# Second layernorm statistics moved from VectorE bn_stats/bn_aggr to accumulator outputs of the residual add and a ScalarE square pass

A Trainium2 kernel in raw Bass, reviewed for correctness before it was run.

## The reference

~~~python
import numpy as np
import jax
import jax.numpy as jnp
def _softmax(x, axis=-1):
    return jax.nn.softmax(x, axis=axis)
def _gelu(x):
    return jax.nn.gelu(x, approximate=True)
def _silu(x):
    return jax.nn.silu(x)
def _sigmoid(x):
    return jax.nn.sigmoid(x)
def _layernorm(x, axis=-1, eps=1e-05):
    m = jnp.mean(x, axis=axis, keepdims=True)
    v = jnp.var(x, axis=axis, keepdims=True)
    return (x - m) / jnp.sqrt(v + eps)
def _scatter_add(tgt, idx, src, axis=0):
    return tgt.at[idx].add(src)
def _segment_sum(src, seg, n):
    return jax.ops.segment_sum(src, seg, n)
kernel_name = 'mk_xattn_ffn_d1_seqx_r8_b4ca40'
def setup_inputs(seed: int=0):
    np.random.seed(seed)
    _w = jnp.asarray
    def _rec_inputs():
        import jax
        import jax.numpy as jnp
        _rk = jax.random.key(seed)
        x = 7.22e-05 + 1 * jax.random.normal(jax.random.fold_in(_rk, 1), (4, 256, 256), jnp.float32)
        _lenS = 256 - jax.random.randint(jax.random.fold_in(_rk, 7), (4,), 0, max(1, 256 // 4) + 1, jnp.int32)
        _lenS2 = 256 - jax.random.randint(jax.random.fold_in(_rk, 8), (4,), 0, max(1, 256 // 4) + 1, jnp.int32)
        _ctx_1024P = jax.random.normal(jax.random.fold_in(_rk, 11), (4, 16, 128), jnp.float32)
        _ctx_1024c = jax.random.dirichlet(jax.random.fold_in(_rk, 511), 0.3 * jnp.ones((16,), jnp.float32), (4, 256))
        _ctx_1024t = jnp.einsum('bsk,bkd->bsd', _ctx_1024c, _ctx_1024P)
        _ctx_1024t = _ctx_1024t * jax.lax.rsqrt(jnp.mean(jnp.square(_ctx_1024t)) + 1e-12) * 0.953939
        ctx_1024 = 2.81802e-05 + 1.00001 * (_ctx_1024t + 0.3 * jax.random.normal(jax.random.fold_in(_rk, 611), (4, 256, 128), jnp.float32))
        return (x, ctx_1024)
    x, ctx_1024 = _rec_inputs()
    def _L0_xattn_setup():
        import jax, jax.numpy as jnp
        import numpy as np
        key = jax.random.key(seed)
        ks = jax.random.split(key, 6)
        B, L, N, C, D = (8, 64, 256, 128, 128)
        return {'teacher_logits': jax.random.normal(ks[0], (B, L, N), dtype=jnp.float32), 'teacher_features': jax.random.normal(ks[1], (B, N, C), dtype=jnp.float32), 'Wq': jax.random.normal(ks[2], (D, C), dtype=jnp.float32) * (1.0 / np.sqrt(C)), 'bq': jnp.zeros((D,), dtype=jnp.float32), 'Wk': jax.random.normal(ks[3], (D, C), dtype=jnp.float32) * (1.0 / np.sqrt(C)), 'bk': jnp.zeros((D,), dtype=jnp.float32)}
    _L0_xattn_all = _L0_xattn_setup()
    _L0_xattn_in = {k: v for k, v in _L0_xattn_all.items() if k in ('Wq', 'bq', 'Wk', 'bk')}
    del _L0_xattn_all
    def _L0_ffn_setup():
        import jax, jax.numpy as jnp
        import numpy as np
        FP8_MAX = 448.0
        GLOBAL_DIV = 448.0 * 6.0
        def _fp8(x):
            return x.astype(jnp.float8_e4m3fn).astype(jnp.float32)
        def _reorder_quantize_x(x, idx):
            scale = jnp.max(jnp.abs(x)) / GLOBAL_DIV
            xr = (x / scale)[:, idx]
            scale_x = jnp.max(jnp.abs(xr), axis=1, keepdims=True) / FP8_MAX
            qx = _fp8(xr / scale_x)
            return (qx, scale_x, scale)
        def _qlinear(qx, scale_x, scale, W, idx, out_idx=None):
            Wr = W[:, idx]
            w_scale = jnp.max(jnp.abs(Wr), axis=1, keepdims=True) / FP8_MAX
            qw = _fp8(Wr / w_scale)
            y = qx * scale_x @ (qw * w_scale).T * scale
            if out_idx is not None:
                y = y[:, out_idx]
            return y
        key = jax.random.key(seed)
        ks = jax.random.split(key, 6)
        B, S, H, I = (2, 128, 256, 704)
        return {'x': jax.random.normal(ks[0], (B, S, H), jnp.float32), 'w_gate': jax.random.normal(ks[1], (I, H), jnp.float32) * 0.02, 'w_up': jax.random.normal(ks[2], (I, H), jnp.float32) * 0.02, 'w_down': jax.random.normal(ks[3], (H, I), jnp.float32) * 0.02, 'up_reorder_index': jax.random.permutation(ks[4], jnp.arange(H, dtype=jnp.int64)), 'down_reorder_index': jax.random.permutation(ks[5], jnp.arange(I, dtype=jnp.int64))}
    _L0_ffn_all = _L0_ffn_setup()
    _L0_ffn_in = {k: v for k, v in _L0_ffn_all.items() if k in ('w_gate', 'w_up', 'w_down', 'up_reorder_index', 'down_reorder_index')}
    del _L0_ffn_all
    return {'x': x, 'ctx_1024': ctx_1024, 'L0_xattn_Wq': _L0_xattn_in['Wq'], 'L0_xattn_bq': _L0_xattn_in['bq'], 'L0_xattn_Wk': _L0_xattn_in['Wk'], 'L0_xattn_bk': _L0_xattn_in['bk'], 'L0_ffn_w_gate': _L0_ffn_in['w_gate'], 'L0_ffn_w_up': _L0_ffn_in['w_up'], 'L0_ffn_w_down': _L0_ffn_in['w_down'], 'L0_ffn_up_reorder_index': _L0_ffn_in['up_reorder_index'], 'L0_ffn_down_reorder_index': _L0_ffn_in['down_reorder_index']}
def reference(x, ctx_1024, L0_xattn_Wq, L0_xattn_bq, L0_xattn_Wk, L0_xattn_bk, L0_ffn_w_gate, L0_ffn_w_up, L0_ffn_w_down, L0_ffn_up_reorder_index, L0_ffn_down_reorder_index):
    import jax
    import jax.numpy as jnp
    def _L0_xattn_ref(teacher_logits, teacher_features, Wq, bq, Wk, bk):
        import jax, jax.numpy as jnp
        import numpy as np
        query = jnp.einsum('bnc,dc->bnd', teacher_features, Wq) + bq
        key = jnp.einsum('bnc,dc->bnd', teacher_features, Wk) + bk
        energy = jnp.einsum('bnd,bmd->bnm', query, key)
        attention = jax.nn.softmax(energy, axis=-1)
        x_m = jnp.einsum('bln,bmn->blm', teacher_logits, attention)
        return x_m
    def _L0_ffn_ref(x, w_gate, w_up, w_down, up_reorder_index, down_reorder_index):
        import jax, jax.numpy as jnp
        import numpy as np
        FP8_MAX = 448.0
        GLOBAL_DIV = 448.0 * 6.0
        def _fp8(x):
            return x.astype(jnp.float8_e4m3fn).astype(jnp.float32)
        def _reorder_quantize_x(x, idx):
            scale = jnp.max(jnp.abs(x)) / GLOBAL_DIV
            xr = (x / scale)[:, idx]
            scale_x = jnp.max(jnp.abs(xr), axis=1, keepdims=True) / FP8_MAX
            qx = _fp8(xr / scale_x)
            return (qx, scale_x, scale)
        def _qlinear(qx, scale_x, scale, W, idx, out_idx=None):
            Wr = W[:, idx]
            w_scale = jnp.max(jnp.abs(Wr), axis=1, keepdims=True) / FP8_MAX
            qw = _fp8(Wr / w_scale)
            y = qx * scale_x @ (qw * w_scale).T * scale
            if out_idx is not None:
                y = y[:, out_idx]
            return y
        B, S, H = x.shape
        xf = x.reshape(B * S, H)
        qx, sx, sc = _reorder_quantize_x(xf, up_reorder_index)
        g = _qlinear(qx, sx, sc, w_gate, up_reorder_index, out_idx=down_reorder_index)
        u = _qlinear(qx, sx, sc, w_up, up_reorder_index, out_idx=down_reorder_index)
        t = jax.nn.silu(g) * u
        qt, st, sct = _reorder_quantize_x(t, down_reorder_index)
        y = _qlinear(qt, st, sct, w_down, down_reorder_index)
        return y.reshape(B, S, H)
    x = x + _L0_xattn_ref(_layernorm(x, axis=-1), ctx_1024, L0_xattn_Wq, L0_xattn_bq, L0_xattn_Wk, L0_xattn_bk)
    x = x + _L0_ffn_ref(_layernorm(x, axis=-1), L0_ffn_w_gate, L0_ffn_w_up, L0_ffn_w_down, L0_ffn_up_reorder_index, L0_ffn_down_reorder_index)
    return x
_drawn_inputs = setup_inputs
def setup_inputs(seed=0):
    import zlib
    import numpy as np
    out = dict(_drawn_inputs(seed))
    spreads = {'L0_xattn_bq': (0.0, 0.1), 'L0_xattn_bk': (0.0, 0.1)}
    factors = {}
    for name, (base, spread) in spreads.items():
        noise = np.random.default_rng([zlib.crc32(name.encode()), seed]).standard_normal(out[name].shape)
        drawn = base * np.exp(spread * noise) if base else spread * noise
        out[name] = jnp.asarray(drawn.astype(out[name].dtype))
    for name, factor in factors.items():
        out[name] = (out[name] * factor).astype(out[name].dtype)
    return out
~~~

## The kernel before

This version passed the check below.

Parts that the change does not touch are left out, as marked.

~~~python
from contextlib import ExitStack
import concourse.bass as bass
from concourse import mybir
P = 128
F32 = mybir.dt.float32
BF16 = mybir.dt.bfloat16
F32R = mybir.dt.float32r
U16 = mybir.dt.uint16
I32 = mybir.dt.int32
ALU = mybir.AluOpType
ACT = mybir.ActivationFunctionType
AX_X = mybir.AxisListType.X
FP8_MAX = 448.0
LN_EPS = 1e-5
GRID = 2.0 ** 20
LEAST = 1.5 * 2.0 ** -6
EXPONENT_BITS = 0x7F80
HALF_BIT = 0x0040
WARM_UP = 6
KEEP_BUSY = 2
def build(nc, x, x_t, ctx_t, wqk, w_gate_up, w_down, down_idx, out):
    B, L, N = x.shape
    C = ctx_t.shape[0]
    I = w_gate_up.shape[0]
    LT = L // P
    NC = N // P
    T = B * LT
    KC = -(-I // P)
    fresh = [min(P, I - P * k) for k in range(KC)]
    IH = I // 2
    HB = B // 2
    LAST = (T - 1) % 2
# ... lines 33 to 41 left out
    with ExitStack() as ctx:
        def sb(name, shape, dt=F32):
            return ctx.enter_context(nc.sbuf_tensor(name, shape, dt))
        def bank(name, banks=1):
            return ctx.enter_context(nc.psum_tensor(name, [P, banks, 512], F32))
        def sem(name):
            return ctx.enter_context(nc.semaphore(name))
        wqk_sb = sb("wqk_sb", [P, 2 * P + 2])
        ctx_sb = sb("ctx_sb", [P, B * N])
        x_sb = sb("x_sb", [P, B, LT, N])
        idx_sb = sb("idx_sb", [P, KC], I32)
        wup_sb = sb("wup_sb", [P, KC, 2, N])
        wdn_sb = sb("wdn_sb", [P, NC, I])
        ident = sb("ident", [P, P])
        identb = sb("identb", [P, P], BF16)
        minus_half = sb("minus_half", [P, HB * LT])
        warm_w = sb("warm_w", [P, P])
        zero = sb("zero", [P, 1])
        warm_exp = sb("warm_exp", [P, 1])
        warm_silu = sb("warm_silu", [P, 1])
        qT = sb("qT", [P, B * N])
        kT = sb("kT", [P, B * N])
        xT = sb("xT", [P, B, NC, L])
        neg_max = sb("neg_max", [P, B, 2])
        att = sb("att", [P, B, 2, N])
        z = sb("z", [P, B, 2])
        rz = sb("rz", [P, B, 2])
        spread_rz = sb("spread_rz", [P, B, 2, P])
        minus_mean = sb("minus_mean", [P, 1])
        attT = sb("attT", [P, B, NC, N])
        bn1 = sb("bn1", [P, T, 6])
        apart1 = sb("apart1", [P, T])
        both1 = sb("both1", [P, T])
        square1 = sb("square1", [P, T])
        ve1 = sb("ve1", [P, T])
        rstd1 = sb("rstd1", [P, T])
        x1 = sb("x1", [P, B, LT, N])
        bn2 = sb("bn2", [P, T, 6])
        mv2 = sb("mv2", [P, T, 2])
        ve2 = sb("ve2", [P, T])
        rstd2 = sb("rstd2", [P, T])
        xc2 = xT
        peak_x = sb("peak_x", [P, T])
        rec_x = sb("rec_x", [P, T])
        s_x = sb("s_x", [P, T])
        rowscale = sb("rowscale", [P, T])
        abs_x = sb("abs_x", [P, B, LT, N], BF16)
        grid_x = sb("grid_x", [P, B, LT, N], BF16)
        sum_x = sb("sum_x", [P, B, LT, N])
        q_x = sb("q_x", [P, B, LT, N], BF16)
        qxT = sb("qxT", [P, B, NC, L])
        peak_w = sb("peak_w", [P, KC, 2])
        rec_w = sb("rec_w", [P, KC, 2])
        s_w = sb("s_w", [P, KC, 2])
        grid_w = sb("grid_w", [P, KC, 2, N], BF16)
        sum_w = sb("sum_w", [P, KC, 2, N])
        q_w = sb("q_w", [P, KC, 2, N], BF16)
        deq_w = sum_w
        w_hi = sb("w_hi", [P, NC, 2, I])
        w_lo = sb("w_lo", [P, NC, 2, I])
        peak_d = sb("peak_d", [P, NC])
        rec_d = sb("rec_d", [P, NC])
        s_d = sb("s_d", [P, NC])
        abs_d = sb("abs_d", [P, NC, I], BF16)
        grid_d = sb("grid_d", [P, NC, I], BF16)
        sum_d = sb("sum_d", [P, NC, I])
        q_d = sb("q_d", [P, NC, KC * P], BF16)
        wdnT = sb("wdnT", [P, KC, N], BF16)
        wdnT_order = nc.dram_tensor("wdnT_order", [I, N], BF16, kind="Internal").ap()
        wdnT_in_order = sb("wdnT_in_order", [P, KC, N], BF16)
        down_scale = sb("down_scale", [P, N])
        act_g = sb("act_g", [P, 3, I])
        t_sb = sb("t_sb", [P, 2, I])
# ... lines 115 to 123 left out
        y_sb = sb("y_sb", [P, 2, N])
        o_sb = x_sb[:, :, :, :].rearrange("p b j n -> p (b j) n")
        bank_a, bank_b = bank("bank_a"), bank("bank_b")
        gate_ps, up_ps = bank("gate_ps", 2), bank("up_ps", 2)
# ... lines 128 to 166 left out
        attT_evac = sem("attT_evac")
        xc2_done = sem("xc2_done")
        abs_x_done = sem("abs_x_done")
        qxT_evac = sem("qxT_evac")
# ... lines 171 to 184 left out
        rz_done = sem("rz_done")
        x1_done = sem("x1_done")
        stats2_done = sem("stats2_done")
        peak_x_done = sem("peak_x_done")
        s_x_done = sem("s_x_done")
# ... lines 190 to 222 left out
        def _(sp):
            def load_x(b):
                sp.dma_start(x_sb[:, b], x[b].rearrange("(j p) n -> p j n", p=P)).then_inc(x_in[b], 16)
            def load_up(k):
                sp.dma_start(wup_sb[:, k].rearrange("p a n -> p (a n)"), w_gate_up[chunk(k)]).then_inc(wup_in[k], 16)
# ... lines 228 to 266 left out
            sp.wait_ge(out_done, 16 * T)
        @block.gpsimd
        def _(pool):
            steps = [0]
            at = {}
            def step(ins, name=None):
                ins.then_inc(pool_step, 1)
                steps[0] += 1
                at[name] = steps[0]
            def after(name):
                pool.wait_ge(pool_step, at[name])
            def scatter(k):
                if k == 0:
                    pool.wait_ge(idx_in, 16)
                    pool.wait_ge(wdT_in, 16 * NC)
                nc.gpsimd.indirect_dma_start(
                    out=wdnT_order, out_offset=bass.IndirectOffsetOnAxis(ap=idx_sb[0:fresh[k], k:k + 1], axis=0),
                    in_=wdnT[0:fresh[k], k], in_offset=None,
                ).then_inc(wdnT_scattered, 16)
            def halves_apart(h):
                four = slice(HB * LT * h, HB * LT * (h + 1))
                pool.wait_ge(stats1_done, HB * (h + 1))
                step(nc.gpsimd.tensor_tensor(apart1[:, four], bn1[:, four, 1], bn1[:, four, 4], ALU.subtract),
                     ("apart1", h))
            def sum_of_halves(h):
                four = slice(HB * LT * h, HB * LT * (h + 1))
                pool.wait_ge(stats1_done, HB * (h + 1))
                step(nc.gpsimd.tensor_tensor(both1[:, four], bn1[:, four, 2], bn1[:, four, 5], ALU.add), ("both1", h))
            def square_apart(h):
                four = slice(HB * LT * h, HB * LT * (h + 1))
                after(("apart1", h))
                step(nc.gpsimd.tensor_tensor(square1[:, four], apart1[:, four], apart1[:, four], ALU.mult),
                     ("square1", h))
            def weigh_apart(h):
                four = slice(HB * LT * h, HB * LT * (h + 1))
                after(("square1", h))
                step(nc.gpsimd.tensor_scalar(square1[:, four], square1[:, four], N / 4.0, N * LN_EPS, ALU.mult, ALU.add),
                     ("weighed1", h))
            def add_eps1(h):
                four = slice(HB * LT * h, HB * LT * (h + 1))
                after(("weighed1", h))
                after(("both1", h))
                step(nc.gpsimd.tensor_tensor(ve1[:, four], both1[:, four], square1[:, four], ALU.add), ("ve1", h))
            def rstd1_of(h):
                four = slice(HB * LT * h, HB * LT * (h + 1))
                after(("ve1", h))
                nc.gpsimd.tensor_tensor(rstd1[:, four], ve1[:, four], minus_half[:, :], ALU.pow)\
                    .then_inc(rstd1_done, 1)
            def add_eps2(h):
                four = slice(HB * LT * h, HB * LT * (h + 1))
                pool.wait_ge(stats2_done, HB * (h + 1))
                step(nc.gpsimd.tensor_scalar(ve2[:, four], mv2[:, four, 1], LN_EPS, FP8_MAX ** 4, ALU.add,
                                             ALU.mult), ("ve2", h))
            def rstd2_of(h):
                four = slice(HB * LT * h, HB * LT * (h + 1))
                after(("ve2", h))
                step(nc.gpsimd.tensor_tensor(rstd2[:, four], ve2[:, four], minus_half[:, :], ALU.pow), ("rstd2", h))
            def rowscale_of(b):
                pair = slice(LT * b, LT * b + LT)
                after(("rstd2", b // HB))
                pool.wait_ge(peak_x_done, b + 1)
                nc.gpsimd.tensor_tensor(rowscale[:, pair], rstd2[:, pair], peak_x[:, pair],
                                        ALU.mult).then_inc(rowscale_done, 1)
            def subtract_x(b):
                pool.wait_ge(sum_x_done[b], 1)
                nc.gpsimd.tensor_tensor(q_x[:, b], sum_x[:, b], grid_x[:, b], ALU.subtract)\
                    .then_inc(q_x_done, 1)
            def add_grid_up(k):
                pool.wait_ge(scaled_w, k + 1)
                pool.wait_ge(grid_w_done, k // 2 + 1)
                nc.gpsimd.tensor_tensor(sum_w[:, k], sum_w[:, k], grid_w[:, k], ALU.add).then_inc(sum_w_done[k], 1)
            def subtract_up(k):
                pool.wait_ge(sum_w_done[k], 1)
                nc.gpsimd.tensor_tensor(q_w[:, k], sum_w[:, k], grid_w[:, k], ALU.subtract).then_inc(q_w_done, 1)
            def subtract_down(j):
                pool.wait_ge(sum_d_done[j], 1)
                nc.gpsimd.tensor_tensor(q_d[:, j, 0:I], sum_d[:, j], grid_d[:, j], ALU.subtract).then_inc(q_d_done, 1)
            def yscale_of(i):
                pool.wait_ge(peak_t_done, i + 1)
                pool.wait_ge(rowscale_done, i // LT + 1)
                nc.gpsimd.tensor_tensor(yscale[:, i:i + 1], rowscale[:, i:i + 1], peak_t[:, i:i + 1], ALU.mult)\
                    .then_inc(yscale_done, 1)
            def subtract_t(i):
                pool.wait_ge(sum_t_done[i], 1)
                if i >= 2:
                    pool.wait_ge(tT_ready, i - 1)
                nc.gpsimd.tensor_tensor(q_t[:, i % 2], sum_t[:, i % 2], grid_t[:, i % 2], ALU.subtract)\
                    .then_inc(q_t_done[i], 1)
            def subtract_last(h):
                pool.wait_ge(sum_last_done, h + 1)
                pool.wait_ge(tT_ready, T - 2)
                nc.gpsimd.tensor_tensor(q_t[:, LAST, part(h)], sum_t[:, LAST, part(h)], grid_t[:, LAST, part(h)],
                                        ALU.subtract).then_inc(q_last_done[h], 1)
            def add_residual(i):
                pool.wait_ge(y_scaled, i + 1)
                nc.gpsimd.tensor_tensor(o_sb[:, i], y_sb[:, i % 2], x1[:, i // LT, i % LT], ALU.add)\
                    .then_inc(out_ready[i], 1)
            nc.gpsimd.memset(ident[:, :], 0.0)
            step(nc.gpsimd.memset(minus_half[:, :], -0.5), "cleared")
            after("cleared")
            step(nc.gpsimd.affine_select(out=ident[:, :], in_=ident[:, :], compare_op=ALU.not_equal, fill=1.0,
                                         base=0, pattern=[[-1, P]], channel_multiplier=1), "ident")
            after("ident")
            nc.gpsimd.tensor_copy(identb[:, :], ident[:, :])
            nc.gpsimd.memset(minus_mean[:, :], -float(N) ** -0.5).then_inc(consts_ready, 1)
            add_grid_up(0)
            add_grid_up(1)
# ... lines 374 to 427 left out
            yscale_of(6)
            add_residual(1)
            subtract_t(6)
            subtract_last(0)
            yscale_of(7)
            add_residual(3)
            add_residual(4)
            add_residual(5)
            add_residual(6)
        @block.scalar
        def _(act):
            def evac_q(h):
                act.wait_ge(wqk_in, 16)
                act.wait_ge(q_proj_ready, h + 1)
                nc.scalar.activation(qT[:, h * HB * N:(h + 1) * HB * N], proj_ps[0], ACT.Identity,
                                     bias=wqk_sb[:, 2 * P:2 * P + 1]).then_inc(q_evac, 1)
            def evac_k(h):
                act.wait_ge(wqk_in, 16)
                act.wait_ge(k_proj_ready, h + 1)
                nc.scalar.activation(kT[:, h * HB * N:(h + 1) * HB * N], proj_ps[1], ACT.Identity,
                                     bias=wqk_sb[:, 2 * P + 1:2 * P + 2]).then_inc(k_evac, 1)
            def exps(b):
                act.wait_ge(max_done, b + 1)
                for j in range(2):
                    last = nc.scalar.activation(att[:, b, j], scores_ps[b % 2][:, j], ACT.Exp,
                                                bias=neg_max[:, b, j:j + 1], accum_out=z[:, b, j:j + 1])
                last.then_inc(exp_done, 1)
            def evac_attT(b):
                act.wait_ge(consts_ready, 1)
                act.wait_ge(attT_ready, b + 1)
                nc.scalar.activation(attT[:, b], attT_ps, ACT.Identity, bias=minus_mean[:, 0:1],
                                     scale=float(N) ** 0.5)\
                    .then_inc(attT_evac, 1)
            def centre_x1(b):
                act.wait_ge(stats2_done, b + 1)
                for j in range(LT):
                    i = LT * b + j
                    last = nc.scalar.activation(xc2[:, b, j], x1[:, b, j], ACT.Identity,
                                                bias=mv2[:, i, 0:1], scale=-1.0)
                last.then_inc(xc2_done, 1)
            def absolute_x(b):
                act.wait_ge(xc2_done, b + 1)
                nc.scalar.activation(abs_x[:, b], xc2[:, b], ACT.Abs, scale=GRID).then_inc(abs_x_done, 1)
            def evac_qxT(b):
                act.wait_ge(qxT_ready, b + 1)
                nc.scalar.activation(qxT[:, b].bitcast(F32R), qxT_ps, ACT.Copy, scale=-1.0).then_inc(qxT_evac, 1)
            def absolute_down(j):
                act.wait_ge(wdn_in, 16)
                nc.scalar.activation(abs_d[:, j], wdn_sb[:, j], ACT.Abs, scale=GRID).then_inc(abs_d_done, 1)
            def scale_up(k):
                act.wait_ge(s_w_done, k // 2 + 1)
                for a in range(2):
                    last = nc.scalar.activation(sum_w[:, k, a], wup_sb[:, k, a], ACT.Copy, scale=s_w[:, k, a:a + 1])
                last.then_inc(scaled_w, 1)
            def dequantise(k):
                act.wait_ge(q_w_done, k + 1)
                act.wait_ge(peak_w_done, k + 1)
                for a in range(2):
                    last = nc.scalar.activation(deq_w[:, k, a], q_w[:, k, a], ACT.Copy, scale=peak_w[:, k, a:a + 1])
                last.then_inc(deq_done, 1)
            def evac_up(k):
                act.wait_ge(wuT_ready, k + 1)
                cols = slice(k * P, k * P + fresh[k])
                nc.scalar.activation(w_hi[:, :, :, cols].bitcast(F32R), wuT_ps[:, :, :, P - fresh[k]:], ACT.Copy)\
                    .then_inc(w_hi_done, 1)
            def evac_scales():
                act.wait_ge(spread_ready, 1)
                nc.scalar.activation(down_scale[:, :].rearrange("p (a n) -> p a n", a=2), spread_ps, ACT.Copy,
                                     scale=FP8_MAX ** -2).then_inc(spread_evac, 1)
            def load_silu():
                nc.scalar.activation(warm_silu[:, :], zero[:, :], ACT.Silu)
            def silu(i):
                act.wait_ge(gate_ready, i + 1)
                act.wait_ge(rowscale_done, i // LT + 1)
                if i >= 3:
                    act.wait_ge(t_done, i - 2)
                nc.scalar.activation(halves(act_g[:, i % 3]), gate_ps[:, :, 0:IH], ACT.Silu,
                                     scale=rowscale[:, i:i + 1]).then_inc(silu_done, 1)
            def absolute_t(i):
                act.wait_ge(t_done, i + 1)
                if i >= 2:
                    act.wait_ge(grid_t_done, i - 1)
                nc.scalar.activation(abs_t[:, i % 2], t_sb[:, i % 2], ACT.Abs, scale=GRID)\
                    .then_inc(abs_t_done, 1)
            def evac_tT(i):
                act.wait_ge(tT_ready, i + 1)
                if i >= 2:
                    act.wait_ge(y_ready, i - 1)
                nc.scalar.activation(tT[:, i % 2], tT_ps, ACT.Copy).then_inc(tT_evac, 1)
            def evac_last(h):
                act.wait_ge(tT_last_ready, h + 1)
                act.wait_ge(y_ready, T - 2)
                nc.scalar.activation(tT[:, LAST, halfk(h)], tT_last_ps[h][:, halfk(h)], ACT.Copy)\
                    .then_inc(tT_last_evac, 1)
            def load_wqk():
                act.dma_start(wqk_sb[:, :], wqk).then_inc(wqk_in, 16)
            def load_up(k):
                act.dma_start(wup_sb[:, k].rearrange("p a n -> p (a n)"), w_gate_up[chunk(k)]).then_inc(wup_in[k], 16)
            load_wqk()
            load_up(0)
            load_up(2)
            load_up(4)
            act.wait_ge(warm_ready, 1)
            nc.scalar.activation(warm_exp[:, :], zero[:, :], ACT.Exp)
            evac_k(0)
            evac_q(0)
            scale_up(0)
            scale_up(1)
            exps(0)
            evac_k(1)
            exps(1)
            scale_up(2)
            scale_up(3)
            evac_attT(0)
            evac_q(1)
            scale_up(4)
            scale_up(5)
            evac_scales()
            evac_attT(1)
            dequantise(0)
            absolute_down(0)
            exps(2)
            exps(3)
            evac_up(0)
            dequantise(1)
            dequantise(2)
            evac_up(1)
            centre_x1(0)
            evac_attT(2)
            absolute_down(1)
            absolute_x(0)
            evac_up(2)
            dequantise(3)
            dequantise(4)
            dequantise(5)
            evac_up(3)
            evac_attT(3)
            centre_x1(1)
            evac_up(4)
            load_silu()
            evac_qxT(0)
            absolute_x(1)
            evac_up(5)
            centre_x1(2)
            absolute_x(2)
            silu(0)
            centre_x1(3)
            silu(1)
            evac_qxT(1)
            absolute_x(3)
            absolute_t(0)
            absolute_t(1)
            silu(2)
            silu(3)
            evac_qxT(2)
            evac_tT(0)
            absolute_t(2)
            absolute_t(3)
            silu(4)
            evac_tT(1)
            evac_qxT(3)
            silu(5)
            absolute_t(4)
            silu(6)
            evac_tT(2)
            absolute_t(5)
            silu(7)
            evac_tT(3)
            absolute_t(6)
            evac_tT(4)
            absolute_t(7)
            evac_tT(5)
            evac_tT(6)
            evac_last(0)
            evac_last(1)
        @block.vector
        def _(dve):
            steps = [0]
            at = {}
            def step(ins, name=None):
                ins.then_inc(dve_step, 1)
                steps[0] += 1
                at[name] = steps[0]
            def after(name):
                dve.wait_ge(dve_step, at[name])
            def bn_stats(which, src, bn, b):
                for j in range(LT):
                    step(nc.vector.bn_stats(bn[:, LT * b + j], src[:, b, j]), (which, "bn", b, j))
            def bn_aggr(which, bn, mv, done, b):
                for j in range(LT):
                    after((which, "bn", b, j))
                    last = nc.vector.bn_aggr(mv[:, LT * b + j], bn[:, LT * b + j])
                last.then_inc(done, 1)
            def bn_stats1(b):
                dve.wait_ge(x_in[b], 16)
                for j in range(LT):
                    last = nc.vector.bn_stats(bn1[:, LT * b + j], x_sb[:, b, j])
                last.then_inc(stats1_done, 1)
            def bn_stats2(b):
                dve.wait_ge(x1_done, b + 1)
                bn_stats(2, x1, bn2, b)
            def bn_aggr2(b):
                bn_aggr(2, bn2, mv2, stats2_done, b)
            def score_max(b):
                dve.wait_ge(scores_ready, b + 1)
                nc.vector.tensor_reduce(neg_max[:, b], scores_ps[b % 2], AX_X, ALU.max,
                                        negate=True).then_inc(max_done, 1)
            def reciprocal_of_z(b):
                dve.wait_ge(exp_done, b + 1)
                nc.vector.reciprocal(rz[:, b], z[:, b]).then_inc(rz_done, 1)
            def spread_of_z(b):
                dve.wait_ge(rz_done, b + 1)
                dve.wait_ge(ident_ready, 1)
                nc.vector.tensor_tensor(spread_rz[:, b], ident_ps.unsqueeze(1).to_broadcast([P, 2, P]),
                                        rz[:, b].unsqueeze(2).to_broadcast([P, 2, P]), ALU.mult)\
                    .then_inc(spread_rz_done[b], 1)
            def residual(b):
                dve.wait_ge(xm_ready, b + 1)
                dve.wait_ge(rstd1_done, b // HB + 1)
                for j in range(LT):
                    i = LT * b + j
                    last = nc.vector.scalar_tensor_tensor(x1[:, b, j], xm_ps[:, j], rstd1[:, i:i + 1],
                                                          x_sb[:, b, j], ALU.mult, ALU.add)
                last.then_inc(x1_done, 1)
            def invert(peak, rec, name):
                step(nc.vector.reciprocal(rec, peak), ("rec", name))
            def scales(rec, s, done, name):
                after(("rec", name))
                nc.vector.tensor_scalar(s, rec, FP8_MAX, None, ALU.mult).then_inc(done, 1)
            def exponents(grid, v_bits, name):
                step(nc.vector.tensor_scalar(grid.bitcast(U16), v_bits, EXPONENT_BITS, HALF_BIT, ALU.bitwise_and,
                                             ALU.bitwise_or), ("bits", name))
            def floor(grid, name):
                after(("bits", name))
                return nc.vector.tensor_scalar(grid, grid, LEAST, GRID, ALU.max, ALU.mult)
            def scaled_grids(grid, absolute, s):
                return nc.vector.tensor_scalar(grid, absolute, s, LEAST * GRID, ALU.mult, ALU.max)
            def peak_of_x(b):
                dve.wait_ge(xc2_done, b + 1)
                nc.vector.tensor_reduce(peak_x[:, LT * b:LT * b + LT], xc2[:, b], AX_X, ALU.max,
                                        apply_absolute_value=True).then_inc(peak_x_done, 1)
            def reciprocal_x(b):
                pair = slice(LT * b, LT * b + LT)
                dve.wait_ge(peak_x_done, b + 1)
                invert(peak_x[:, pair], rec_x[:, pair], ("x", b))
            def scales_x(b):
                pair = slice(LT * b, LT * b + LT)
                scales(rec_x[:, pair], s_x[:, pair], s_x_done, ("x", b))
            def upper_halves(v):
                return v.bitcast(U16).rearrange("p (n u) -> p n u", u=2)[:, :, 1]
            def grids_x(b):
                dve.wait_ge(abs_x_done, b + 1)
                dve.wait_ge(s_x_done, b + 1)
                for j in range(LT):
                    i = LT * b + j
                    last = scaled_grids(grid_x[:, b, j], abs_x[:, b, j], s_x[:, i:i + 1])
                last.then_inc(grid_x_done, 1)
            def add_grid_x(b):
                dve.wait_ge(grid_x_done, b + 1)
                for j in range(LT):
                    i = LT * b + j
                    last = nc.vector.scalar_tensor_tensor(sum_x[:, b, j], xc2[:, b, j], s_x[:, i:i + 1],
                                                          grid_x[:, b, j], ALU.mult, ALU.add)
                last.then_inc(sum_x_done[b], 1)
            def peak_of_up(k):
                dve.wait_ge(wup_in[k], 16)
                nc.vector.tensor_reduce(peak_w[:, k], wup_sb[:, k], AX_X, ALU.max,
                                        apply_absolute_value=True).then_inc(peak_w_done, 1)
            def reciprocal_up(p):
# ... lines 697 to 709 left out
            def add_grid_up(k):
                dve.wait_ge(scaled_w, k + 1)
                dve.wait_ge(grid_w_done, k // 2 + 1)
                nc.vector.tensor_tensor(sum_w[:, k], sum_w[:, k], grid_w[:, k], ALU.add).then_inc(sum_w_done[k], 1)
            def peak_of_down():
                dve.wait_ge(wdn_in, 16)
                nc.vector.tensor_reduce(peak_d[:, :], wdn_sb[:, :, :], AX_X, ALU.max,
                                        apply_absolute_value=True).then_inc(peak_d_done, 1)
            def reciprocal_down():
# ... lines 719 to 726 left out
            def add_grid_down(j):
                dve.wait_ge(s_d_done, 1)
                dve.wait_ge(grid_d_done, j + 1)
                nc.vector.scalar_tensor_tensor(sum_d[:, j], wdn_sb[:, j], s_d[:, j:j + 1], grid_d[:, j], ALU.mult,
                                               ALU.add).then_inc(sum_d_done[j], 1)
            def split_up(k):
                dve.wait_ge(w_hi_done, k + 1)
                cols = slice(k * P, k * P + fresh[k])
                nc.vector.tensor_tensor(w_lo[:, :, :, cols].bitcast(F32R), wuT_ps[:, :, :, P - fresh[k]:],
                                        w_hi[:, :, :, cols], ALU.subtract).then_inc(w_lo_done, 1)
            def hidden(i):
                dve.wait_ge(up_ready, i + 1)
                dve.wait_ge(silu_done, i + 1)
                if i >= 2:
                    dve.wait_ge(abs_t_done, i - 1)
                    dve.wait_ge(sum_t_done[i - 2], 1)
                nc.vector.tensor_tensor(halves(t_sb[:, i % 2]), up_ps[:, :, 0:IH], halves(act_g[:, i % 3]),
                                        ALU.mult).then_inc(t_done, 1)
            def peak_of_t(i):
                dve.wait_ge(t_done, i + 1)
                nc.vector.tensor_reduce(peak_t[:, i:i + 1], t_sb[:, i % 2], AX_X, ALU.max,
                                        apply_absolute_value=True).then_inc(peak_t_done, 1)
            def reciprocal_t(i):
# ... lines 750 to 761 left out
            def add_grid_t(i):
# ... lines 763 to 765 left out
                if i >= 2:
                    dve.wait_ge(q_t_done[i - 2], 1)
                nc.vector.scalar_tensor_tensor(sum_t[:, j], t_sb[:, j], s_t[:, col], grid_t[:, j], ALU.mult, ALU.add)\
                    .then_inc(sum_t_done[i], 1)
            def grids_last(h):
                dve.wait_ge(abs_t_done, T)
                dve.wait_ge(s_t_done, T)
                dve.wait_ge(q_t_done[T - 3], 1)
                step(scaled_grids(grid_t[:, LAST, part(h)], abs_t[:, LAST, part(h)], s_t[:, T - 1:T]),
                     ("grid_last", h))
            def add_grid_last(h):
                dve.wait_ge(s_t_done, T)
                after(("grid_last", h))
                nc.vector.scalar_tensor_tensor(sum_t[:, LAST, part(h)], t_sb[:, LAST, part(h)], s_t[:, T - 1:T],
                                               grid_t[:, LAST, part(h)], ALU.mult, ALU.add)\
                    .then_inc(sum_last_done, 1)
            def subtract_last(h):
                dve.wait_ge(sum_last_done, h + 1)
                dve.wait_ge(tT_ready, T - 2)
                nc.vector.tensor_tensor(q_t[:, LAST, part(h)], sum_t[:, LAST, part(h)], grid_t[:, LAST, part(h)],
                                        ALU.subtract).then_inc(q_last_done[h], 1)
            def scale_y(i):
# ... lines 788 to 792 left out
                dve.wait_ge(yscale_done, i + 1)
                nc.vector.scalar_tensor_tensor(y_sb[:, i % 2], y_ps[i % 2], yscale[:, i:i + 1], down_scale[:, :],
                                               ALU.mult, ALU.mult).then_inc(y_scaled, 1)
            def add_residual(i):
                dve.wait_ge(y_scaled, i + 1)
                nc.vector.tensor_tensor(o_sb[:, i], y_sb[:, i % 2], x1[:, i // LT, i % LT], ALU.add)\
                    .then_inc(out_ready[i], 1)
            nc.vector.memset(q_d[:, :, I:], 0.0).then_inc(pad_ready, 1)
            nc.vector.memset(zero[:, :], 0.0).then_inc(warm_ready, 1)
            nc.vector.memset(warm_w[:, :], 0.0).then_inc(warm_ready, 1)
            bn_stats1(0)
            peak_of_up(0)
            peak_of_up(1)
            reciprocal_up(0)
            peak_of_up(2)
            scales_up(0)
            peak_of_up(3)
            peak_of_up(4)
            score_max(0)
            reciprocal_up(1)
            exponents_up(0)
            score_max(1)
            floor_up(0)
            scales_up(1)
            reciprocal_of_z(0)
            peak_of_up(5)
            spread_of_z(0)
            bn_stats1(1)
            reciprocal_up(2)
            reciprocal_of_z(1)
            scales_up(2)
            spread_of_z(1)
            peak_of_down()
            reciprocal_down()
            exponents_up(1)
            scales_down()
            floor_up(1)
            exponents_up(2)
            floor_up(2)
            score_max(2)
            score_max(3)
            add_grid_up(4)
            bn_stats1(2)
            residual(0)
            bn_stats2(0)
            split_up(0)
            reciprocal_of_z(2)
            reciprocal_of_z(3)
            bn_aggr2(0)
            spread_of_z(2)
            bn_stats1(3)
            residual(1)
            split_up(1)
            bn_stats2(1)
            spread_of_z(3)
            peak_of_x(0)
            bn_aggr2(1)
            reciprocal_x(0)
            grids_down(0)
            scales_x(0)
            split_up(2)
            grids_x(0)
            add_grid_down(0)
            grids_down(1)
            add_grid_x(0)
            split_up(3)
            residual(2)
            peak_of_x(1)
            bn_stats2(2)
            split_up(4)
            add_grid_down(1)
            reciprocal_x(1)
            residual(3)
            split_up(5)
            bn_aggr2(2)
            bn_stats2(3)
            scales_x(1)
            bn_aggr2(3)
            grids_x(1)
            add_grid_x(1)
            peak_of_x(2)
            hidden(0)
            reciprocal_x(2)
            scales_x(2)
            peak_of_t(0)
            grids_x(2)
            reciprocal_t(0)
            add_grid_x(2)
            scales_t(0)
            peak_of_x(3)
            hidden(1)
            grids_t(0)
            reciprocal_x(3)
            add_grid_t(0)
            peak_of_t(1)
            hidden(2)
            reciprocal_t(1)
            scales_x(3)
            scales_t(1)
            grids_x(3)
            grids_t(1)
            add_grid_x(3)
            add_grid_t(1)
            peak_of_t(2)
            hidden(3)
            reciprocal_t(2)
            peak_of_t(3)
            scales_t(2)
            reciprocal_t(3)
            grids_t(2)
            scales_t(3)
            add_grid_t(2)
# ... lines 905 to 944 left out
        def _(pe):
# ... lines 946 to 981 left out
            def attend(b):
                pe.wait_ge(xT_in[b // HB], 16)
                pe.wait_ge(attT_evac, b + 1)
                if b:
                    pe.wait_ge(x1_done, b)
                for j in range(LT):
                    for c in range(NC):
# ... lines 989 to 1053 left out
            def down(i):
                pe.wait_ge(tT_evac, i + 1)
                if i == 0:
                    pe.wait_ge(wdnT_in, 32)
                    pe.wait_ge(x1_done, B)
                if i == 1:
                    pe.wait_ge(w_lo_done, KC)
# ... lines 1061 to 1178 left out
_INPUTS = ("x", "x_t", "ctx_t", "wqk", "w_gate_up", "w_down", "down_idx")
def kernel(x, ctx_1024, L0_xattn_Wq, L0_xattn_bq, L0_xattn_Wk, L0_xattn_bk, L0_ffn_w_gate, L0_ffn_w_up,
# ... lines 1181 to 1201 left out
    aps = [nc.dram_tensor(f"{n}_dram", arrays[n].shape, mybir.dt.from_np(arrays[n].dtype),
                          kind="ExternalInput").ap() for n in _INPUTS]
    out = nc.dram_tensor("out_dram", arrays["x"].shape, F32, kind="ExternalOutput").ap()
# ... lines 1205 to 1208 left out
~~~

## The change

The change takes the second layernorm's statistics off VectorE, which carries much of the kernel's elementwise work. The residual add now also gives the row sum through `accum_out=total2`, and ScalarE centres with `total2 - N*x1`. A new ScalarE pass, `squares_x`, sums the squares into `var2`. The extra factor N in `xc2` is folded into the constants of `add_eps2`, so `rowscale` is unchanged and the quantised values keep their scaling.

~~~diff
--- before.py
+++ after.py
@@ -75,10 +75,11 @@
         square1 = sb("square1", [P, T])
         ve1 = sb("ve1", [P, T])
         rstd1 = sb("rstd1", [P, T])
         x1 = sb("x1", [P, B, LT, N])
-        bn2 = sb("bn2", [P, T, 6])
-        mv2 = sb("mv2", [P, T, 2])
+        total2 = sb("total2", [P, T])
+        squares = sb("squares", [P, N], BF16)
+        var2 = sb("var2", [P, T])
         ve2 = sb("ve2", [P, T])
         rstd2 = sb("rstd2", [P, T])
         xc2 = xT
         peak_x = sb("peak_x", [P, T])
@@ -314,10 +315,10 @@
                     .then_inc(rstd1_done, 1)
             def add_eps2(h):
                 four = slice(HB * LT * h, HB * LT * (h + 1))
                 pool.wait_ge(stats2_done, HB * (h + 1))
-                step(nc.gpsimd.tensor_scalar(ve2[:, four], mv2[:, four, 1], LN_EPS, FP8_MAX ** 4, ALU.add,
-                                             ALU.mult), ("ve2", h))
+                step(nc.gpsimd.tensor_scalar(ve2[:, four], var2[:, four], FP8_MAX ** 4 / N,
+                                             LN_EPS * N * N * FP8_MAX ** 4, ALU.mult, ALU.add), ("ve2", h))
             def rstd2_of(h):
                 four = slice(HB * LT * h, HB * LT * (h + 1))
                 after(("ve2", h))
                 step(nc.gpsimd.tensor_tensor(rstd2[:, four], ve2[:, four], minus_half[:, :], ALU.pow), ("rstd2", h))
@@ -458,14 +459,20 @@
                 nc.scalar.activation(attT[:, b], attT_ps, ACT.Identity, bias=minus_mean[:, 0:1],
                                      scale=float(N) ** 0.5)\
                     .then_inc(attT_evac, 1)
             def centre_x1(b):
-                act.wait_ge(stats2_done, b + 1)
+                act.wait_ge(x1_done, b + 1)
                 for j in range(LT):
                     i = LT * b + j
                     last = nc.scalar.activation(xc2[:, b, j], x1[:, b, j], ACT.Identity,
-                                                bias=mv2[:, i, 0:1], scale=-1.0)
+                                                bias=total2[:, i:i + 1], scale=-float(N))
                 last.then_inc(xc2_done, 1)
+            def squares_x(b):
+                act.wait_ge(xc2_done, b + 1)
+                for j in range(LT):
+                    i = LT * b + j
+                    last = nc.scalar.activation(squares[:, :], xc2[:, b, j], ACT.Square, accum_out=var2[:, i:i + 1])
+                last.then_inc(stats2_done, 1)
             def absolute_x(b):
                 act.wait_ge(xc2_done, b + 1)
                 nc.scalar.activation(abs_x[:, b], xc2[:, b], ACT.Abs, scale=GRID).then_inc(abs_x_done, 1)
             def evac_qxT(b):
@@ -555,8 +562,9 @@
             centre_x1(0)
             evac_attT(2)
             absolute_down(1)
             absolute_x(0)
+            squares_x(0)
             evac_up(2)
             dequantise(3)
             dequantise(4)
             dequantise(5)
@@ -566,16 +574,19 @@
             evac_up(4)
             load_silu()
             evac_qxT(0)
             absolute_x(1)
+            squares_x(1)
             evac_up(5)
             centre_x1(2)
             absolute_x(2)
+            squares_x(2)
             silu(0)
             centre_x1(3)
             silu(1)
             evac_qxT(1)
             absolute_x(3)
+            squares_x(3)
             absolute_t(0)
             absolute_t(1)
             silu(2)
             silu(3)
@@ -609,26 +620,13 @@
                 steps[0] += 1
                 at[name] = steps[0]
             def after(name):
                 dve.wait_ge(dve_step, at[name])
-            def bn_stats(which, src, bn, b):
-                for j in range(LT):
-                    step(nc.vector.bn_stats(bn[:, LT * b + j], src[:, b, j]), (which, "bn", b, j))
-            def bn_aggr(which, bn, mv, done, b):
-                for j in range(LT):
-                    after((which, "bn", b, j))
-                    last = nc.vector.bn_aggr(mv[:, LT * b + j], bn[:, LT * b + j])
-                last.then_inc(done, 1)
             def bn_stats1(b):
                 dve.wait_ge(x_in[b], 16)
                 for j in range(LT):
                     last = nc.vector.bn_stats(bn1[:, LT * b + j], x_sb[:, b, j])
                 last.then_inc(stats1_done, 1)
-            def bn_stats2(b):
-                dve.wait_ge(x1_done, b + 1)
-                bn_stats(2, x1, bn2, b)
-            def bn_aggr2(b):
-                bn_aggr(2, bn2, mv2, stats2_done, b)
             def score_max(b):
                 dve.wait_ge(scores_ready, b + 1)
                 nc.vector.tensor_reduce(neg_max[:, b], scores_ps[b % 2], AX_X, ALU.max,
                                         negate=True).then_inc(max_done, 1)
@@ -646,9 +644,10 @@
                 dve.wait_ge(rstd1_done, b // HB + 1)
                 for j in range(LT):
                     i = LT * b + j
                     last = nc.vector.scalar_tensor_tensor(x1[:, b, j], xm_ps[:, j], rstd1[:, i:i + 1],
-                                                          x_sb[:, b, j], ALU.mult, ALU.add)
+                                                          x_sb[:, b, j], ALU.mult, ALU.add,
+                                                          accum_out=total2[:, i:i + 1])
                 last.then_inc(x1_done, 1)
             def invert(peak, rec, name):
                 step(nc.vector.reciprocal(rec, peak), ("rec", name))
             def scales(rec, s, done, name):
@@ -833,21 +832,17 @@
             score_max(3)
             add_grid_up(4)
             bn_stats1(2)
             residual(0)
-            bn_stats2(0)
             split_up(0)
             reciprocal_of_z(2)
             reciprocal_of_z(3)
-            bn_aggr2(0)
             spread_of_z(2)
             bn_stats1(3)
             residual(1)
             split_up(1)
-            bn_stats2(1)
             spread_of_z(3)
             peak_of_x(0)
-            bn_aggr2(1)
             reciprocal_x(0)
             grids_down(0)
             scales_x(0)
             split_up(2)
@@ -857,18 +852,14 @@
             add_grid_x(0)
             split_up(3)
             residual(2)
             peak_of_x(1)
-            bn_stats2(2)
             split_up(4)
             add_grid_down(1)
             reciprocal_x(1)
             residual(3)
             split_up(5)
-            bn_aggr2(2)
-            bn_stats2(3)
             scales_x(1)
-            bn_aggr2(3)
             grids_x(1)
             add_grid_x(1)
             peak_of_x(2)
             hidden(0)
~~~

## The check

The check is the build for the chip, then a run in the instruction-level simulator with its race detector on. The run must end, and the outputs must be finite and agree with the reference within bounds. The ways it can end:

A. it passes
B. a data race: two accesses to the same memory (SBUF, PSUM or DRAM) that nothing orders, a PSUM bank conflict among them
C. a semaphore race: a wait that different increments can meet, or an increment or clear that is not ordered with a wait and can change what the wait sees
D. deadlock or hang: instructions wait on each other for ever, whether the build finds the cycle, the simulator stops, or the run times out
E. NaN or inf turns up in an output or on the way
F. wrong values: finite, but they differ from the reference by more than the check allows
G. a read of memory that was never written or still holds another tile's data, or an access out of bounds
H. the build refuses the kernel: no space, an operand or instruction that the hardware rules do not allow, or a check of the builder such as low-precision accumulation
I. the chip stops the program with an error

## The review, before the run

**Scaling (safe).**
- `bias=total2`, `scale=-float(N)` gives xc2 = N(mean − x1). The sign is as before, so `evac_qxT`'s `scale=-1.0` still holds.
- `var2` is N³·var. Multiplied by `FP8_MAX ** 4 / N` and added to `LN_EPS * N * N * FP8_MAX ** 4`, it gives N²(var+eps)·448⁴.
- `rstd2` falls by 256 while `peak_x` rises by 256, so `rowscale` is unchanged.
- N is 256, a power of two, so `abs_x`, `s_x` and the grids scale exactly. Values near 1e15 in `ve2` fit fp32.

**Accumulators (probably safe).** `total2` and `var2` are F32. The Trainium skill's "ScalarE activation tables" page says the accumulator adds fp32 results, so the BF16 `squares` output does not degrade `var2`. Each accumulator column is written once. That the builder accepts `accum_out` on `scalar_tensor_tensor` is not shown here.

**`total2`, `x1` (safe).** VectorE writes them and ScalarE reads them after `act.wait_ge(x1_done, b + 1)`. The last instruction of `residual` carries the increment, the same idiom the removed `bn_stats2` relied on.

**`xc2` aliasing `xT` (safe).** `centre_x1(b)` overwrites what `attend(b)` reads. `x1_done` follows `residual`, which waits `xm_ready, b + 1`, so the PE reads have ended.

**`var2` (safe as memory).** ScalarE alone increments `stats2_done`, four times in all. GpSimd waits for 2 and 4. The totals match.

**`squares` (some doubt).** Eight ScalarE activations write the same scratch. Nothing waits between j=0 and j=1. Nobody reads it and the engine is FIFO. A detector that demands completion order for same-engine writes would object.

**SBUF (safe).** The net growth is about 320 bytes per partition. A rough sum of the declared tensors is near 209 KB, against about 208 KiB (212,992 bytes) usable.

**Order of progress (least trusted).** Previously `stats2_done` reached 2 at `bn_aggr2(1)` on VectorE. That was well before `grids_x(0)` and `add_grid_x(0)`, and independent of the quantised x.

Now the second increment comes from `squares_x(1)`, which ScalarE reaches only after `evac_qxT(0)`. That call waits `qxT_ready, 1`. PE cannot transpose `q_x[:, 0]` until GpSimd runs `subtract_x(0)`, which increments `q_x_done`.

GpSimd also runs `add_eps2(0)`, which waits `stats2_done, HB * (h + 1)` = 2. GpSimd issues in order, so every `subtract_x(0)` must precede `add_eps2(0)`. Otherwise the cycle closes:
- GpSimd waits for `squares_x(1)`.
- ScalarE waits in `evac_qxT(0)`.
- PE waits for `subtract_x(0)`, which stands behind `add_eps2(0)`.

The second half has the same shape. `add_eps2(1)` needs the fourth increment, from `squares_x(3)`. That follows `evac_qxT(1)`, which needs `subtract_x(1)`. Formerly `bn_aggr2(3)` came before `grids_x(1)` and `add_grid_x(1)`.

The change does not touch the GpSimd issue list, and that part is not shown. Under the old timing, `add_eps2(0)` became ready several VectorE operations before `sum_x_done[0]`. Its natural slot was therefore ahead of `subtract_x(0)`. The helpers are also defined in the order `add_eps2`, `rstd2_of`, `rowscale_of`, `subtract_x`. The visible tail likewise puts `yscale_of(6)` before `subtract_t(6)`. No visible line rules the cycle out, and either half is enough to stop the run.

**Other waits on ScalarE (safe).** `silu(0)` and `silu(1)` need `rowscale_done` 1, which needs `squares_x(1)`, earlier on ScalarE. `peak_of_x(2)` needs `centre_x1(2)`, still before `silu(0)`. `centre_x1` waiting on `x1_done` only relaxes the order.

**Removed VectorE steps (safe).** `dve_step` numbers are recomputed at build. VectorE's later read of `x1` in `add_residual` stays ordered by `y_scaled`.

Chances: A 37%, B 11%, C 1%, D 41%, E 1%, F 4%, G 1%, H 4%, I 0%.

Forecast: D

## The result

The version failed with a data race.

~~~text
RaceCondition: Single-core race (core 0)
WRITE(squares) without proper synchronization with prior op WRITE(squares) which is Activation instruction #47, but this WRITE is only synchronized with Activation instructions through #43.
Prior Instruction I-351 : ACT Activation wait:S[xc2_done]>=1 out=[dt.bfloat16@squares_set:[[256, 128], [1, 256]], dt.float32@var2_set:[[8, 128], [1, 1]]] in=[dt.float32@xT_set:[[2048, 128], [1, 256]], 0, 1, 0] func=ActivationFunctionType.Square 
Current Instruction I-352 : ACT Activation out=[dt.bfloat16@squares_set:[[256, 128], [1, 256]], dt.float32@var2_set+1:[[8, 128], [1, 1]]] in=[dt.float32@xT_set+256:[[2048, 128], [1, 256]], 0, 1, 0] func=ActivationFunctionType.Square  update:S[stats2_done]++1
~~~

## The repair

A later version passed the same check. Against the failing version:

~~~diff
--- before.py
+++ after.py
@@ -71,19 +71,18 @@
         attT = sb("attT", [P, B, NC, N])
         bn1 = sb("bn1", [P, T, 6])
         apart1 = sb("apart1", [P, T])
         both1 = sb("both1", [P, T])
         square1 = sb("square1", [P, T])
         ve1 = sb("ve1", [P, T])
         rstd1 = sb("rstd1", [P, T])
         x1 = sb("x1", [P, B, LT, N])
         total2 = sb("total2", [P, T])
-        squares = sb("squares", [P, N], BF16)
         var2 = sb("var2", [P, T])
         ve2 = sb("ve2", [P, T])
         rstd2 = sb("rstd2", [P, T])
         xc2 = xT
         peak_x = sb("peak_x", [P, T])
         rec_x = sb("rec_x", [P, T])
         s_x = sb("s_x", [P, T])
         rowscale = sb("rowscale", [P, T])
         abs_x = sb("abs_x", [P, B, LT, N], BF16)
@@ -464,19 +463,19 @@
                 for j in range(LT):
                     i = LT * b + j
                     last = nc.scalar.activation(xc2[:, b, j], x1[:, b, j], ACT.Identity,
                                                 bias=total2[:, i:i + 1], scale=-float(N))
                 last.then_inc(xc2_done, 1)
             def squares_x(b):
                 act.wait_ge(xc2_done, b + 1)
                 for j in range(LT):
                     i = LT * b + j
-                    last = nc.scalar.activation(squares[:, :], xc2[:, b, j], ACT.Square, accum_out=var2[:, i:i + 1])
+                    last = nc.scalar.activation(wup_sb[:, b, j], xc2[:, b, j], ACT.Square, accum_out=var2[:, i:i + 1])
                 last.then_inc(stats2_done, 1)
             def absolute_x(b):
                 act.wait_ge(xc2_done, b + 1)
                 nc.scalar.activation(abs_x[:, b], xc2[:, b], ACT.Abs, scale=GRID).then_inc(abs_x_done, 1)
             def evac_qxT(b):
                 act.wait_ge(qxT_ready, b + 1)
                 nc.scalar.activation(qxT[:, b].bitcast(F32R), qxT_ps, ACT.Copy, scale=-1.0).then_inc(qxT_evac, 1)
             def absolute_down(j):
                 act.wait_ge(wdn_in, 16)
@@ -554,44 +553,44 @@
             dequantise(0)
             absolute_down(0)
             exps(2)
             exps(3)
             evac_up(0)
             dequantise(1)
             dequantise(2)
             evac_up(1)
             centre_x1(0)
+            squares_x(0)
             evac_attT(2)
             absolute_down(1)
             absolute_x(0)
-            squares_x(0)
             evac_up(2)
             dequantise(3)
             dequantise(4)
             dequantise(5)
             evac_up(3)
             evac_attT(3)
             centre_x1(1)
+            squares_x(1)
             evac_up(4)
             load_silu()
             evac_qxT(0)
             absolute_x(1)
-            squares_x(1)
             evac_up(5)
             centre_x1(2)
+            squares_x(2)
             absolute_x(2)
-            squares_x(2)
             silu(0)
             centre_x1(3)
+            squares_x(3)
             silu(1)
             evac_qxT(1)
             absolute_x(3)
-            squares_x(3)
             absolute_t(0)
             absolute_t(1)
             silu(2)
             silu(3)
             evac_qxT(2)
             evac_tT(0)
             absolute_t(2)
             absolute_t(3)
             silu(4)
~~~

## Which parts matter

Each of these was run through the same check:

- the repair without its part at lines 80 to 80 (from `squares = sb("squares", [P, N], BF16)`) of the failing version: passed the check
- only the part of the repair at lines 473 to 473 (from `last = nc.scalar.activation(squares[:, :], xc2[:, b, j], ACT.Square, a`) of the failing version: deadlocked ("DeadlockException: Deadlock detected! / simulate(): machine quiescent with 20 timeline(s) still parked — deadlock: /   core 0 I-1002: parked on SemWait { wait: SyncWait { sync_type: semaphore, id: 179, ant_name: Some("q_x_done"), wait_mode: sem_ge_imm, wait_value: Some(1), wait_reg: None }, receive_overhead_ns: 12 }")
- only the part of the repair at lines 566 to 566 (from `squares_x(0)`) of the failing version: deadlocked ("DeadlockException: Deadlock detected! / simulate(): machine quiescent with 20 timeline(s) still parked — deadlock: /   core 0 I-155: parked on SemWait { wait: SyncWait { sync_type: semaphore, id: 157, ant_name: Some("stats2_done"), wait_mode: sem_ge_imm, wait_value: Some(2), wait_reg: None }, receive_overhead_ns: 35 }")
- the repair without its part at lines 563 to 563 (from `evac_attT(2)`) of the failing version: deadlocked ("DeadlockException: Deadlock detected! / simulate(): machine quiescent with 17 timeline(s) still parked — deadlock: /   core 0 I-155: parked on SemWait { wait: SyncWait { sync_type: semaphore, id: 157, ant_name: Some("stats2_done"), wait_mode: sem_ge_imm, wait_value: Some(2), wait_reg: None }, receive_overhead_ns: 35 }")
- the repair without its part at lines 566 to 566 (from `squares_x(0)`) of the failing version: failed with a data race ("RaceCondition: Single-core race (core 0) / WRITE(wup_sb) without proper synchronization with prior op WRITE(wup_sb) which is Activation instruction #44, but this WRITE is only synchronized with Activation instructions through #43. / Prior Instruction I-344 : ACT Activation wait:S[xc2_done]>=1 out=[dt.float32@wup_sb_set:[[3072, 128], [1, 256]], dt.float32@var2_set:[[8, 128], [1, 1]]] in=[dt.float32@xT_set:[[2048, 128], [1, 256]], 0, 1, 0] func=ActivationFunctionType.Square ")
- the repair without its part at lines 574 to 574 (from `evac_up(4)`) of the failing version: deadlocked ("DeadlockException: Deadlock detected! / simulate(): machine quiescent with 17 timeline(s) still parked — deadlock: /   core 0 I-155: parked on SemWait { wait: SyncWait { sync_type: semaphore, id: 157, ant_name: Some("stats2_done"), wait_mode: sem_ge_imm, wait_value: Some(2), wait_reg: None }, receive_overhead_ns: 35 }")

## Why

**The fault.** `squares_x(b)` loops over j and both trips write the whole of one scratch tile:

`last = nc.scalar.activation(squares[:, :], xc2[:, b, j], ACT.Square, accum_out=var2[:, i:i + 1])`

The only wait, `act.wait_ge(xc2_done, b + 1)`, stands before the loop. The j=0 activation increments no semaphore, and nothing waits between it and j=1. The two writes to `squares` therefore overlap with no semaphore ordering them.

**How the message comes about.**
- The prior instruction writes `var2_set` and reads `xT_set` from offset 0, so it is b=0, j=0.
- The current one writes `var2_set+1`, reads `xT_set+256` and carries `stats2_done`, so it is b=0, j=1.
- If the four DMA starts on ScalarE's queue are counted with its activations, #43 is the second activation of `centre_x1(0)`, the one that increments `xc2_done`. `evac_attT(2)`, `absolute_down(1)` and `absolute_x(0)` are #44 to #46, and j=0 is #47.
- So `xc2_done` orders j=1 after #43, and nothing reaches #47. That counting convention is inferred, but it fits both printed numbers.

**A second fault lies behind the first.** With only the line 473 part, the race is gone and the run deadlocks, parked on `q_x_done`. In ScalarE's order `evac_qxT(0)` comes before `absolute_x(1)` and `squares_x(1)`.
- `squares_x(1)` gives the second `stats2_done`. In the visible code, a wait for 2 belongs to `add_eps2(0)`, since HB is 2.
- `evac_qxT(0)` waits for `qxT_ready`, which presumably needs `q_x_done` from `subtract_x(0)` through PE.
- If GpSimd issues `add_eps2(0)` before `subtract_x(0)`, each engine waits for another. That list is left out, but the parked waits fit.

The failing version meets the race first because `squares_x(0)` precedes `evac_qxT(0)`. The run with only the part at 566 drops that call, and with it one `stats2_done` increment. It ends in a deadlock, parked on `stats2_done` for 2, with no race reported.

**What the repair does.**
- Line 473 sends the discarded squares to `wup_sb[:, b, j]`, a separate slot for each b and j. This cures the race, because no two of these eight writes overlap any more. `wup_sb` also holds the up weights. `scale_up` reads slots 0 to 3 earlier in ScalarE's list, and the full repair passed with this reuse.
- It alone is not enough. Moving the calls earlier puts `squares_x(1)` ahead of `evac_qxT(0)` and opens the cycle.
- The runs without the parts at 563 and 574 drop `squares_x(0)` and `squares_x(1)` altogether. In each, the second `stats2_done` would come from `squares_x(2)`, which stands behind `evac_qxT(0)`, and the wait for 2 is the one printed as parked. That fits the same cycle, though these runs change the number of increments as well as the order.
- The run without the part at 566 calls `squares_x(0)` twice. The same kind of race returns, now on `wup_sb`, with prior #44 ordered only through #43.
- Deleting the `squares` declaration is irrelevant: the repair passes without it.

**Not settled.** No run separates the moves of `squares_x(2)` and `squares_x(3)`, so whether the second half would also deadlock is open. A scratch indexed by j in place of `wup_sb`, with the same moves, is not run.

## On a chip

The race itself should do no harm: no printed line reads `squares`, `var2` has its own column for each write, and the Trainium skill's "PSUM — Partial Sum Buffer" page calls ScalarE's queue strict FIFO, so only the checker objects. The order of waits behind it is different. A cycle of semaphore waits, as in the simulator's deadlock, would hang a chip too; that rests on the code and the simulator runs, not on a chip run.

## The review in hindsight

The review saw the exact cause: "Eight ScalarE activations write the same scratch. Nothing waits between j=0 and j=1." It also said that "A detector that demands completion order for same-engine writes would object." Against that it set "Nobody reads it and the engine is FIFO", gave B 11% and chose D.

The unchecked assumption was that issue order on one engine might satisfy the detector. The printed code argues against that. `absolute_x` waits on `xc2_done`, which ScalarE itself increments, and VectorE's `step`/`after` pairs guard its own results. `exps` and `centre_x1` also loop over j without a wait, but they write `att[:, b, j]` and `xc2[:, b, j]`, which are disjoint slots.

The second omission was not ranking the two suspicions in time. `squares_x(0)` stands before `evac_qxT(0)` in ScalarE's list, so the overlapping writes happen before the suspected stall.

The deadlock analysis for the first half fits the runs, though the GpSimd list it rests on is not printed. The run with only line 473 repaired deadlocks on `q_x_done`. The review's claim that "either half is enough" is not shown for the second half.

## What to carry to other kernels

When an instruction is run only for its accumulator output, its throwaway main output is still a write. In hand-synchronised code, check that each such write has its own slot, or that a wait or an explicit drain orders the later write after the earlier one, because the race detector here flags two such overlapping writes of one engine when they are unordered, even if nobody reads the bytes. If the slot is borrowed from another tensor, as `wup_sb` is, check also that the tensor's other reads and writes are ordered with the scratch writes. When a statistic moves to another engine, trace where its semaphore increment now falls in that engine's list against the waits in front of it. If two faults are suspected, place both in issue order to see which the run meets first.
